# A change to a kernel

A Trainium2 kernel in raw Bass. Each change is traced through the code before it is run; then its result is given, and at the end why.

## The inputs

From the reference program:

~~~python
kernel_name = 'mk_seq_postln_d1_jaxref_r4_1cc643'
_drawn_inputs = setup_inputs
def setup_inputs(seed: int=0):
    np.random.seed(seed)
    _w = jnp.asarray
    def _L0_attn_setup():
        import jax, jax.numpy as jnp
        import numpy as np
        B, T, C = (4, 512, 256)
        H = 16
        D = C // H
        key = jax.random.key(seed)
        k1, k2, k3, k4, k5 = jax.random.split(key, 5)
        s = 0.02
        return {'x': jax.random.normal(k1, (B, T, C), dtype=jnp.float32), 'Wqkv': jax.random.normal(k2, (C, 3 * C), dtype=jnp.float32) * s, 'bqkv': jnp.zeros((3 * C,), dtype=jnp.float32), 'Wout': jax.random.normal(k3, (C, C), dtype=jnp.float32) * s, 'bout': jnp.zeros((C,), dtype=jnp.float32)}
    _L0_attn_in = _L0_attn_setup()
    def _L0_ffn_setup():
        import jax, jax.numpy as jnp
        import numpy as np
        D_IN, D_HID = (256, 1024)
        def _ternary(key, shape):
            return jax.random.randint(key, shape, -1, 2).astype(jnp.float32)
        def _tlin(x, w, s):
            return jnp.einsum('bsi,oi->bso', x, w) * s
        key = jax.random.key(seed)
        ks = jax.random.split(key, 12)
        inv = lambda fan: 1.0 / np.sqrt(fan).astype(np.float32)
        return {'x': jax.random.normal(ks[0], (4, 512, D_IN), dtype=jnp.float32), 'w1_w': _ternary(ks[1], (D_HID, D_IN)), 'w1_s': jax.random.uniform(ks[2], (D_HID,), dtype=jnp.float32) * inv(D_IN), 'w2_w': _ternary(ks[3], (D_HID, D_IN)), 'w2_s': jax.random.uniform(ks[4], (D_HID,), dtype=jnp.float32) * inv(D_IN), 'h1_w': _ternary(ks[5], (D_HID, D_HID)), 'h1_s': jax.random.uniform(ks[6], (D_HID,), dtype=jnp.float32) * inv(D_HID), 'h2_w': _ternary(ks[7], (D_HID, D_HID)), 'h2_s': jax.random.uniform(ks[8], (D_HID,), dtype=jnp.float32) * inv(D_HID), 'w3_w': _ternary(ks[9], (D_IN, D_HID)), 'w3_s': jax.random.uniform(ks[10], (D_IN,), dtype=jnp.float32) * inv(D_HID)}
    _L0_ffn_in = _L0_ffn_setup()
    _d = {'L0_attn_x': _L0_attn_in['x'], 'L0_attn_Wqkv': _L0_attn_in['Wqkv'], 'L0_attn_bqkv': _L0_attn_in['bqkv'], 'L0_attn_Wout': _L0_attn_in['Wout'], 'L0_attn_bout': _L0_attn_in['bout'], 'L0_ffn_w1_w': _L0_ffn_in['w1_w'], 'L0_ffn_w1_s': _L0_ffn_in['w1_s'], 'L0_ffn_w2_w': _L0_ffn_in['w2_w'], 'L0_ffn_w2_s': _L0_ffn_in['w2_s'], 'L0_ffn_h1_w': _L0_ffn_in['h1_w'], 'L0_ffn_h1_s': _L0_ffn_in['h1_s'], 'L0_ffn_h2_w': _L0_ffn_in['h2_w'], 'L0_ffn_h2_s': _L0_ffn_in['h2_s'], 'L0_ffn_w3_w': _L0_ffn_in['w3_w'], 'L0_ffn_w3_s': _L0_ffn_in['w3_s']}
    _x0 = _d['L0_attn_x']
    _d['L0_attn_x'] = jax.random.normal(jax.random.fold_in(jax.random.key(seed), 1), (16, 512, 256), dtype=_x0.dtype)
    del _x0
    return _d
def setup_inputs(seed=0):
    import zlib
    import numpy as np
    out = dict(_drawn_inputs(seed))
    spreads = {'L0_attn_bqkv': (0.0, 0.1), 'L0_attn_bout': (0.0, 0.1)}
    factors = {'L0_attn_Wqkv': 4.786,
     'L0_ffn_w1_w': 8.0,
     'L0_ffn_w1_s': 8.0,
     'L0_ffn_w2_w': 8.0,
     'L0_ffn_w2_s': 8.0,
     'L0_ffn_h1_w': 8.0,
     'L0_ffn_h1_s': 8.0,
     'L0_ffn_h2_w': 8.0,
     'L0_ffn_h2_s': 8.0,
     'L0_ffn_w3_w': 8.0,
     'L0_ffn_w3_s': 8.0}
    for name, (base, spread) in spreads.items():
        noise = np.random.default_rng([zlib.crc32(name.encode()), seed]).standard_normal(out[name].shape)
        drawn = base * np.exp(spread * noise) if base else spread * noise
        out[name] = jnp.asarray(drawn.astype(out[name].dtype))
    for name, factor in factors.items():
        out[name] = (out[name] * factor).astype(out[name].dtype)
    return out
~~~

## The kernel

This version passes the check below. Parts that the changes do not touch are left out, as marked.

~~~python
from contextlib import ExitStack
import numpy as np
import concourse.bass as bass
from concourse import mybir
F32 = mybir.dt.float32
F32R = mybir.dt.float32r
BF16 = mybir.dt.bfloat16
I32 = mybir.dt.int32
ACT = mybir.ActivationFunctionType
ALU = mybir.AluOpType
AX_X = mybir.AxisListType.X
P = 128
B, T, C = 16, 512, 256
H = 16
D = C // H
HID = 1024
SCALE = float(D) ** -0.5
# ... lines 18 to 20 left out
CB = C // P
KB = HID // P
TB = T // P
HALF = T // 2
# ... lines 25 to 32 stand in the diff
def plan_iteration():
# ... lines 34 to 96 stand in the diff
        n = 2 if kind == "den_turn" else 1 if (kind, off, args) in BANKED else 0
        for m in range(n):
            key = (kind, off, args + (m,)) if kind == "den_turn" else (kind, off, args)
# ... lines 100 to 102 left out
BANKS = ring_banks()
def steps_of(i):
    return [s for s in STEPS if i is None or 0 <= i + s[1] < B]
def over(nc, base, name, shape, dt):
    return nc.alloc_sbuf_tensor_at(name, shape, dt, offset=base)
def build(nc, x, xT, w_qk, w_v, w_out, w_ffn, cols_in, b_out, s3, out):
    with ExitStack() as ctx:
        def sb(name, shape, dt=F32):
            return ctx.enter_context(nc.sbuf_tensor(name, shape, dt))
        def psum(name, shape):
            return ctx.enter_context(nc.psum_tensor(name, shape, F32))
        def sem(name):
            return ctx.enter_context(nc.semaphore(name))
        def dram(name, shape):
            return nc.dram_tensor(name, shape, F32, kind="Internal").ap()
        W1 = sb("W1", [P, CB, HID], F32R)
        W2 = sb("W2", [P, CB, HID], F32R)
# ... lines 120 to 122 left out
        FFN = (W1, W2, H1, H2, W3)
        Wqk = sb("Wqk", [P, CB, NG, P])
        Wv = sb("Wv", [P, CB, C])
        Wout = sb("Wout", [P, CB, C])
        Qs = sb("Qs", [P, 2, PAIRS, T], F32R)
        Ks = sb("Ks", [P, 2, PAIRS, T], F32R)
        Vo = sb("Vo", [P, TB, H, VW])
# ... lines 130 to 156 stand in the diff
        b_tot = sb("b_tot", [P, C])
        s3b = sb("s3b", [P, C])
        cols = sb("cols", [P, 40])
        bqk_c, bv_c = cols[:, 0:NG], cols[:, 4:6]
# ... lines 161 to 167 stand in the diff
        lowmax = sb("lowmax", [P, 16])
        ones_c = sb("ones_c", [P, 1])
        flag = sb("flag", [1, 1], I32)
        pS = psum("pS", [P, 2, T])
        pM = psum("pM", [P, 2, T])
# ... lines 173 to 188 stand in the diff
        qk_lo, m_done, nm_lo_done, gated, ffn_full, h_lo = map(sem, ("qk_lo", "m_done", "nm_lo_done", "gated", "ffn_full", "h_lo"))
        x1_lo, rc_done, o_norm, ln1, ln2 = map(sem, ("x1_lo", "rc_done", "o_norm", "ln1", "ln2"))
        mask_done, x_lo, xr_ready, ln1_pow, ln2_pow = map(sem, ("mask_done", "x_lo", "xr_ready", "ln1_pow", "ln2_pow"))
# ... lines 192 to 198 stand in the diff
        def held(eng):
            eng.sem_inc(passed, 1)
        def pipeline(eng, body):
            for i in (-1, 0, 1, 2):
# ... lines 203 to 212 stand in the diff
            return T - kt * P
        def m_cols(t):
            return (t + 1) * P
        block = ctx.enter_context(nc.Block())
        @block.sync
        def _(sp):
# ... lines 219 to 224 stand in the diff
            sp.dma_start(s3b[:], s3.rearrange("(a n) -> a n", a=1).broadcast_to([P, C])).then_inc(params_in, 16)
            def move(i, steps):
# ... lines 227 to 235 stand in the diff
                        need(sp, ln1, b * LN1)
                        held(sp)
                        sp.dma_start(xr[:], x[bass.ds(b, 1)].rearrange("a (t p) c -> p (a t) c", p=P)).then_inc(x_in, 16)
# ... lines 239 to 273 stand in the diff
                        held(sp)
                        if g == 0:
                            need(sp, y_ready, b * 2)
                        held(sp)
                        for j in range(G):
                            at = 64 * (g % 2) + D * j
                            sp.dma_start(Oc[at:at + D, g // 2], Osb[32 * j:32 * j + D]).then_inc(o_moved, 16)
                        sp.dma_start(den_d[g * G:(g + 1) * G], Osb[D:P:32, :]).then_inc(o_moved, 16)
                    elif kind == "den":
# ... lines 283 to 289 stand in the diff
                        half, = a
                        sp.wait_ge(ln2, b * LN2 + 6 * half + 6)
# ... lines 292 to 294 left out
            for i in (-1, 0, 1, 2):
                move(i, steps_of(i))
                if i == -1:
                    sp.wait_ge(raw_in, 16 * len(FFN))
                    for w, r in zip(FFN, raw):
# ... lines 300 to 306 stand in the diff
        def _(pool):
            nc.gpsimd.memset(ident[:], 0.0).then_inc(consts, 1)
            nc.gpsimd.memset(mask[:], 0.0).then_inc(consts, 1)
            nc.gpsimd.memset(sel[:], 1.0).then_inc(consts, 1)
# ... lines 311 to 314 left out
            nc.gpsimd.affine_select(out=ident[:], in_=ident[:], compare_op=ALU.not_equal, fill=1.0, base=0,
                                    pattern=[[-1, P]], channel_multiplier=1).then_inc(consts, 1)
            tri = mask[:, T - P:T]
            nc.gpsimd.affine_select(out=tri, in_=tri, compare_op=ALU.is_ge, fill=NEG, base=0,
                                    pattern=[[-1, P]], channel_multiplier=1).then_inc(consts, 1)
# ... lines 320 to 341 stand in the diff
                            pool.wait_ge(setup_v, 4)
# ... lines 343 to 355 left out
        def _(act):
            for w, r in zip(w_ffn, raw):
                act.dma_start(r, w).then_inc(raw_in, 16)
            def work(i, steps):
                for kind, off, a in steps:
                    b = i + off
# ... lines 362 to 384 stand in the diff
                        kt, = a
                        act.wait_ge(v_ready, b * TB + kt + 1)
# ... lines 387 to 392 left out
                    elif kind == "o_out":
# ... lines 394 to 396 left out
                        if g == 0:
                            need(act, r_ready, b * CB)
                        nc.scalar.activation(Osb[:], pO[:], ACT.Copy).then_inc(o_out, 1)
# ... lines 400 to 446 stand in the diff
            dve.wait_ge(setup_t, 1)
            nc.vector.tensor_tensor(b_tot[:], pM[:, 0, 0:C], b_tot[:], ALU.add).then_inc(setup_v, 1)
            def weight_bits():
                dve.wait_ge(weights_in, 16 * len(FFN))
# ... lines 451 to 458 stand in the diff
                        done += 1
                        dve.wait_ge(setup_v, done)
                        nc.vector.tensor_reduce(lowmax[:, n:n + 1], low[:, 0:m], AX_X, ALU.max).then_inc(setup_v, 1)
# ... lines 462 to 467 left out
            def work(i, steps):
                for kind, off, a in steps:
                    b = i + off
# ... lines 471 to 489 stand in the diff
                        dve.wait_ge(qk_hi, b * NG + g + 1)
                        nc.vector.scalar_tensor_tensor(
                            out=c_lo[:], in0=ring[:, BANKS[kind, off, a]], scalar=bqk_c[:, g:g + 1],
                            in1=c_hi[:].bitcast(F32), op0=ALU.add, op1=ALU.subtract).then_inc(qk_lo, 1)
                    elif kind == "x1_turn":
                        c, = a
# ... lines 496 to 527 stand in the diff
                            nc.vector.tensor_tensor(Oc[:, m], Oc[:, m], ring[:, BANKS[kind, off, (m,)]],
                                                    ALU.mult).then_inc(o_norm, 1)
# ... lines 530 to 584 left out
            for i in (-1, 0, 1, 2):
                work(i, steps_of(i))
                if i == 0:
# ... lines 588 to 602 stand in the diff
                "y": lambda half: (ln1, LN1, 2 * half + 1),
                "x1_turn": lambda c: (x1_lo, CB, c + 1),
# ... lines 605 to 607 left out
            def iteration(i, steps, taken, general):
# ... lines 609 to 616 left out
                def parts(w, act):
                    return (w.bitcast(F32), act.bitcast(F32)) if general else (w, act)
                for kind, off, a in steps:
                    b = i + off
                    if kind == "exp":
# ... lines 622 to 652 stand in the diff
                        n = e_cols(kt)
                        if kt == 0:
# ... lines 655 to 694 left out
                    elif kind == "x1_turn":
                        c, = a
                        pe.wait_ge(ln1, (b + 1) * LN1)
                        to = bank(kind, off, a)
# ... lines 699 to 727 stand in the diff
                    elif kind == "ffn_out":
                        half, = a
# ... lines 730 to 736 stand in the diff
                                    mm = nc.tensor.matmul(to[:, t * C:(t + 1) * C], x_part, w,
                                                          start=(k == 0 and m == 0), stop=(k == KB - 1 and m == 1))
                        mm.then_inc(f_ready, 1)
                for n, (kind, off, a) in taken.items():
                    taken[n] = (kind, off - 1, a)
            def ffn_iterations(taken, general):
                for i in (1, 2):
# ... lines 744 to 761 stand in the diff
            has_low_bits = pe.value_load(flag[0:1, 0:1], min_val=0, max_val=1 << 20)
# ... lines 763 to 798 left out
~~~

## The check

Each version is built for the chip and then run in the instruction-level simulator with its race detector on. The run must end, and the outputs must be finite and agree with the reference within bounds. A version can fail by a data race, a semaphore race, a deadlock, NaN or inf, wrong values, a read of memory that it has not written, or a refusal by the build. The simulator fills memory that was never written with NaN and refuses most reads of bytes that still belong to an earlier tile.

## Change 1, to the kernel above

~~~diff
--- before.py
+++ after.py
@@ -25,8 +25,9 @@
 G = 4
 NG = H // G
 PAIRS = G // 2
-SROWS = 3 * D
-EROWS = SROWS + 2
+PARTS = 4
+SROWS = PARTS * D
+NM_ROWS = 32 + G
 VW = D + 1
 NP_BUF = 4
 MISC = 3
@@ -34,63 +35,81 @@
     steps = []
     def add(kind, off, *args):
         steps.append((kind, off, args))
-    late_hi = []
-    for g in range(NG):
-        maxes = [(g + 1, t, p) for t in reversed(range(TB)) for p in range(PAIRS)] if g + 1 < NG else []
+    def exps(g, between):
+        e = 0
         for kt in range(TB):
             for p in range(PAIRS):
                 add("exp", 0, g, kt, p)
-                for _ in range([2, 1, 1, 0][kt] if p == 0 else [1, 2, 1, 0][kt]):
-                    if maxes:
-                        add("max", 0, *maxes.pop(0))
-            if late_hi:
-                add("ffn_hi", -1, late_hi.pop(0))
+                steps.extend(between.get(e, []))
+                e += 1
             if kt:
                 add("pv", 0, g, kt - 1)
-        if g + 1 < NG:
-            add("neg_max", 0, g + 1)
-        if g == 0:
-            for c in range(CB):
-                add("x1_turn", -1, c)
-        add("gate", -1, 2 * g)
-        add("up", -1, 2 * g)
-        add("gate", -1, 2 * g + 1)
+    def last_pv(g):
         add("pv", 0, g, TB - 1)
         add("o_out", 0, g)
-        add("up", -1, 2 * g + 1)
-        late_hi = [2 * g, 2 * g + 1]
-        if g + 2 < NG:
-            add("stack", 0, g + 2)
-        if g == 2:
-            add("load_x", 0)
-            add("load_xT", 1)
-    for j in late_hi:
-        add("ffn_hi", -1, j)
+        if g != 2:
+            add("stack", 0 if g < 2 else 1, (g + 2) % NG)
+    def hidden(layer, off, half, after):
+        for j in range(KB):
+            add(layer, off, half, j)
+            steps.extend(after.get(j, []))
+    def maxes(off, g):
+        return [("max", off, (g, t, p)) for t in reversed(range(TB)) for p in range(PAIRS)]
+    def gated(off, half, first, at):
+        between = {}
+        for e, n in at:
+            between.setdefault(e, []).append(("gu", off, (half, n)))
+            if n:
+                between[e].append(("ffn_hi", off, (half, n - 1)))
+        for e, more in first.items():
+            between[e] = more + between.get(e, [])
+        return between
+    m = maxes(0, 1)
+    exps(0, {e: [m[e]] for e in range(4)})
+    add("h2", -2, 1, 0)
+    last_pv(0)
+    steps.append(m[4])
+    for j in range(1, KB):
+        add("h2", -2, 1, j)
+        steps.extend({1: [m[5]], 2: [m[6]], 3: [m[7]], 5: [("neg_max", 0, (1,))]}.get(j, []))
+    add("qk", 0, 3)
+    add("ffn_out", -2, 1)
+    add("ln1", -1)
+    add("load_xT", 1)
+    m = maxes(0, 2)
+    exps(1, gated(-1, 0, {0: [("x1_turn", -1, (0,))], 1: [("x1_turn", -1, (1,))], 2: [("ln2", -2, (1,))]},
+                  [(2, 0), (3, 1), (4, 2), (4, 3), (5, 4), (6, 5), (6, 6), (7, 7)]))
+    add("load_x", 0)
+    steps.append(m[0])
+    add("ffn_hi", -1, 0, KB - 1)
+    last_pv(1)
+    steps.extend([m[1], m[2]])
+    hidden("h1", -1, 0, {0: [m[3]], 1: [m[4]], 2: [m[5]], 3: [m[6]], 4: [m[7]], 5: [("neg_max", 0, (2,))]})
+    m = maxes(0, 3)
+    exps(2, {e: [m[e]] for e in range(4)})
+    add("h2", -1, 0, 0)
+    last_pv(2)
+    steps.append(m[4])
+    for j in range(1, KB):
+        add("h2", -1, 0, j)
+        steps.extend({1: [m[5]], 2: [m[6]], 3: [m[7], ("qk", 1, (0,)), ("stack", 1, (0,))], 5: [("neg_max", 0, (3,))]}.get(j, []))
+    add("qk", 1, 1)
+    add("ffn_out", -1, 0)
+    m = maxes(1, 0)
+    exps(3, gated(-1, 1, {2: [("ln2", -1, (0,))]},
+                  [(0, 0), (1, 1), (2, 2), (3, 3), (4, 4), (5, 5), (6, 6), (7, 7)]))
+    steps.append(m[0])
+    add("ffn_hi", -1, 1, KB - 1)
+    last_pv(3)
     add("den", 0)
-    extras = {
-        1: [("qk", 1, (0,))], 2: [("v", 1, (0,))], 3: [("v", 1, (1,))], 4: [("v", 1, (2,))],
-        5: [("qk", 1, (1,)), ("stack", 1, (0,))], 6: [("v", 1, (3,))],
-        8: [("den_turn", 0, ())], 9: [("qk", 1, (2,)), ("stack", 1, (1,))],
-        10: [("y", 0, (0,))], 11: [("y", 0, (1,))], 12: [("ln1_stats", 0, ())], 13: [("qk", 1, (3,))],
-        17: [("ffn_out", -1, (0,))], 19: [("ln2", -1, (0,))],
-        20: [("max", 1, (0, 3, 0))], 21: [("max", 1, (0, 3, 1))], 22: [("max", 1, (0, 2, 0))],
-        23: [("max", 1, (0, 2, 1))], 24: [("max", 1, (0, 1, 0))], 25: [("max", 1, (0, 1, 1))],
-        26: [("max", 1, (0, 0, 0))], 27: [("max", 1, (0, 0, 1))], 29: [("neg_max", 1, (0,))],
-    }
-    u = 0
-    for half in range(2):
-        for layer in ("h1", "h2"):
-            for j in range(KB):
-                add(layer, -1, half, j)
-                steps.extend(extras.get(u, []))
-                u += 1
-    add("ffn_out", -1, 1)
-    add("ln1", 0)
-    add("ln2", -1, 1)
+    add("qk", 1, 2)
+    hidden("h1", -1, 1, {0: [m[1], ("v", 1, (0,))], 1: [m[2], ("v", 1, (1,))], 2: [m[3], ("v", 1, (2,))],
+                         3: [m[4], m[5], ("v", 1, (3,))], 4: [m[6], m[7]], 5: [("neg_max", 1, (0,))],
+                         6: [("den_turn", 0, ())], 7: [("y", 0, (0,)), ("y", 0, (1,)), ("ln1_stats", 0, ())]})
     return steps
 STEPS = plan_iteration()
 BANKED = [s for s in STEPS if s[0] in
-          ("qk", "v", "gate", "up", "h1", "h2", "ffn_out", "y", "x1_turn", "neg_max")]
+          ("qk", "v", "gu", "h1", "h2", "ffn_out", "y", "x1_turn", "neg_max")]
 def ring_banks():
     at, banks = 0, {}
     for kind, off, args in STEPS:
@@ -130,27 +149,25 @@
         Osb = sb("Osb", [P, T])
         Oc = sb("Oc", [P, CB, T])
         low_at = nc.sbuf_base
-        Xhi = sb("Xhi", [P, KB, T], F32R)
-        low = over(nc, low_at, "low_bits", [P, KB * T], I32)
-        Xlo = sb("Xlo", [P, KB, T], F32R)
+        Xhi = sb("Xhi", [P, KB, HALF], F32R)
+        low = over(nc, low_at, "low_bits", [P, 2 * KB * HALF], I32)
+        Xlo = sb("Xlo", [P, KB, HALF], F32R)
+        Yhi = sb("Yhi", [P, KB, HALF], F32R)
+        Ylo = sb("Ylo", [P, KB, HALF], F32R)
         x1Thi = sb("x1Thi", [P, CB, T], F32R)
         x1Tlo = sb("x1Tlo", [P, CB, T], F32R)
-        full = sb("full", [P, 2, T])
+        full_g = sb("full_g", [P, 2, HALF])
+        full_h = sb("full_h", [P, 2, HALF])
         xr = sb("xr", [P, TB, C])
         x1 = sb("x1", [P, TB, C])
         z = sb("z", [P, 2, C])
-        py_at = nc.sbuf_base
         probs = sb("probs", [P, NP_BUF, 2, T])
-        Yhi = over(nc, py_at, "Yhi", [P, KB, HALF], F32R)
-        Ylo = over(nc, py_at + KB * HALF * 4, "Ylo", [P, KB, HALF], F32R)
-        ct_at = nc.sbuf_base
+        c_at = nc.sbuf_base
         c_hi = sb("c_hi", [P, T], F32R)
+        th = over(nc, c_at, "th", [P, 2, HALF], F32)
         c_lo = sb("c_lo", [P, T], F32R)
-        th = over(nc, ct_at, "th", [P, T], F32)
-        xn_at = nc.sbuf_base
         xTs = sb("xTs", [P, CB, T])
-        nm_hi = over(nc, xn_at, "nm_hi", [G, T], F32R)
-        nm_lo = over(nc, xn_at + T * 4, "nm_lo", [G, T], F32R)
+        nm = sb("nm", [NM_ROWS, T], F32R)
         mask = sb("mask", [P, T], BF16)
         ident = sb("ident", [P, P])
         sel = sb("sel", [H, CB, P])
@@ -161,7 +178,6 @@
         s1_c, s2_c, sh1_c, sh2_c = (cols[:, 8 * n:8 * n + 8] for n in (1, 2, 3, 4))
         mx = sb("mx", [P, TB, G])
         dn = sb("dn", [P, H * T // P])
-        rc = sb("rc", [P, H * T // P])
         st1, mv1, rs1 = sb("st1", [P, TB, 6]), sb("mv1", [P, TB, 2]), sb("rs1", [P, TB])
         st2, mv2, rs2 = sb("st2", [P, 2, 6]), sb("mv2", [P, 2, 2]), sb("rs2", [P, 2])
         minus_half = sb("minus_half", [P, TB])
@@ -173,16 +189,16 @@
         pO = psum("pO", [P, T])
         ring = psum("ring", [P, MISC, T])
         raw = [dram(f"raw{n}", w.shape) for n, w in enumerate(w_ffn)]
-        qk_d = dram("qk_d", [2, NG, P, T])
-        nm_d = dram("nm_d", [2, G, T])
+        qk_d = dram("qk_d", [NG, P, PARTS, T])
         den_d = dram("den_d", [H, T])
         rec_d = dram("rec_d", [H, T])
         xT_in, x_in, params_in, raw_in, weights_in = map(sem, ("xT_in", "x_in", "params_in", "raw_in", "weights_in"))
-        qk_saved, nm_saved, nm_in, o_moved = map(sem, ("qk_saved", "nm_saved", "nm_in", "o_moved"))
+        const_rows, osb_set = sem("const_rows"), sem("osb_set")
+        qk_saved, nm_in, o_moved = map(sem, ("qk_saved", "nm_in", "o_moved"))
         stack_in = [sem("stack_in0"), sem("stack_in1")]
         den_in, rec_saved, rec_in, stored = map(sem, ("den_in", "rec_saved", "rec_in", "stored"))
         qk_ready, v_ready, e_ready, m_ready, pv_done = map(sem, ("qk_ready", "v_ready", "e_ready", "m_ready", "pv_done"))
-        nt_ready, xt_ready, g_ready, u_ready, h_ready = map(sem, ("nt_ready", "xt_ready", "g_ready", "u_ready", "h_ready"))
+        nt_ready, xt_ready, gu_ready, h_ready = map(sem, ("nt_ready", "xt_ready", "gu_ready", "h_ready"))
         f_ready, y_ready, r_ready = map(sem, ("f_ready", "y_ready", "r_ready"))
         qk_hi, exp_done, tanh_done, x_hi, h_full = map(sem, ("qk_hi", "exp_done", "tanh_done", "x_hi", "h_full"))
         o_out, nm_hi_done, x1_hi, v_copied = map(sem, ("o_out", "nm_hi_done", "x1_hi", "v_copied"))
@@ -192,7 +208,8 @@
         consts, setup_v, setup_t, passed = map(sem, ("consts", "setup_v", "setup_t", "passed"))
         LN1, LN2 = 7, 12
         N_PARAMS = 6
-        N_CONSTS = 10
+        SAVES = 16 * 5
+        N_CONSTS = 9
         def need(eng, s, n):
             if not (isinstance(n, int) and n <= 0):
                 eng.wait_ge(s, n)
@@ -203,10 +220,11 @@
                 body(i, steps_of(i))
             with eng.Fori(3, B - 1) as i:
                 body(i, steps_of(None))
-            for i in (B - 1, B):
+            for i in (B - 1, B, B + 1):
                 body(i, steps_of(i))
         def e_of(g, kt, p):
             return (g * TB + kt) * PAIRS + p
+        HEADS = NG * TB * G
         def u_of(kind, half, j):
             return (2 * half + (kind == "h2")) * KB + j
         def e_cols(kt):
@@ -219,6 +237,9 @@
             sp.dma_start(Wqk[:], w_qk.rearrange("(c p) g n -> p c g n", p=P)).then_inc(params_in, 16)
             sp.dma_start(cols[:], cols_in).then_inc(params_in, 16)
             sp.dma_start(xTs[:], xT[0].rearrange("(c p) t -> p c t", p=P)).then_inc(xT_in, 16)
+            sp.wait_ge(osb_set, 2)
+            for g in range(NG):
+                sp.dma_start(qk_d[g, :, PARTS - 1], Osb[:]).then_inc(const_rows, 16)
             sp.dma_start(Wv[:], w_v.rearrange("(c p) n -> p c n", p=P)).then_inc(params_in, 16)
             sp.dma_start(Wout[:], w_out.rearrange("(c p) n -> p c n", p=P)).then_inc(params_in, 16)
             sp.dma_start(b_tot[:], b_out.rearrange("(a n) -> a n", a=1).broadcast_to([P, C])).then_inc(params_in, 16)
@@ -227,9 +248,7 @@
                 for kind, off, a in steps:
                     b = i + off
                     if kind == "load_xT" and not (isinstance(b, int) and b == 0):
-                        sp.wait_ge(v_ready, b * TB)
-                        held(sp)
-                        sp.wait_ge(nm_saved, b * (NG * 32))
+                        sp.wait_ge(qk_ready, b * NG)
                         held(sp)
                         sp.dma_start(xTs[:], xT[bass.ds(b, 1)].rearrange("a (c p) t -> p (a c) t", p=P)).then_inc(xT_in, 16)
                     elif kind == "load_x":
@@ -239,35 +258,28 @@
                     elif kind == "qk":
                         g, = a
                         sp.wait_ge(qk_lo, b * NG + g + 1)
-                        sp.dma_start(qk_d[0, g], c_hi[:].bitcast(F32)).then_inc(qk_saved, 16)
-                        sp.dma_start(qk_d[1, g], c_lo[:].bitcast(F32)).then_inc(qk_saved, 16)
+                        for part, src, rows in ((0, c_hi, slice(0, P)), (1, c_hi, slice(0, G * D)), (1, c_lo, slice(G * D, P)),
+                                                (2, c_lo, slice(0, G * D)), (2, c_hi, slice(G * D, P))):
+                            sp.dma_start(qk_d[g, rows, part], src[rows].bitcast(F32)).then_inc(qk_saved, 16)
                     elif kind == "stack":
                         g, = a
                         slot = g % 2
-                        sp.wait_ge(qk_saved, (b * NG + g + 1) * 32)
+                        sp.wait_ge(qk_saved, (b * NG + g + 1) * SAVES)
                         held(sp)
-                        need(sp, e_ready, b * (NG * TB * PAIRS) + (g - 1) * TB * PAIRS)
-                        if g == 0 and isinstance(b, int) and b == 0:
-                            sp.wait_ge(consts, N_CONSTS)
-                        if g == 1 and isinstance(b, int) and b == 0:
-                            sp.wait_ge(consts, N_CONSTS)
-                        for dst, qk, parts in ((Qs, 0, (0, 1, 0)), (Ks, 1, (0, 0, 1))):
-                            for s in range(2):
-                                for r, part in enumerate(parts):
-                                    rows = qk_d[part, g, qk * G * D:(qk + 1) * G * D].rearrange(
-                                        "(p s d) n -> s d p n", p=PAIRS, s=2)[s]
-                                    at = 64 * s + r * D
-                                    sp.dma_start(dst[at:at + D, slot].bitcast(F32), rows).then_inc(stack_in[slot], 16)
+                        need(sp, e_ready, b * HEADS + (g - 1) * TB * G)
+                        if g < 2 and isinstance(b, int) and b == 0:
+                            sp.wait_ge(const_rows, 16 * NG)
+                        held(sp)
+                        for dst, qk in ((Qs, 0), (Ks, 1)):
+                            rows = qk_d[g, qk * G * D:(qk + 1) * G * D].rearrange("(p s d) r n -> (s d r) p n", p=PAIRS, s=2)
+                            sp.dma_start(dst[:, slot].bitcast(F32), rows).then_inc(stack_in[slot], 16)
                     elif kind == "neg_max":
                         g, = a
                         sp.wait_ge(nm_lo_done, b * NG + g + 1)
-                        sp.dma_start(nm_d[0], nm_hi[:].bitcast(F32)).then_inc(nm_saved, 16)
-                        sp.dma_start(nm_d[1], nm_lo[:].bitcast(F32)).then_inc(nm_saved, 16)
-                        sp.wait_ge(nm_saved, (b * NG + g + 1) * 32)
-                        for s in range(2):
-                            at = 64 * s + SROWS
-                            sp.dma_start(Qs[at:at + 2, g % 2].bitcast(F32),
-                                         nm_d.rearrange("h (p s) n -> s h p n", s=2)[s]).then_inc(nm_in, 16)
+                        for j in range(G):
+                            at = 64 * (j % 2) + PARTS - 1
+                            sp.dma_start(Qs[at:at + PARTS + 1:PARTS, g % 2, j // 2].bitcast(F32),
+                                         nm[j:NM_ROWS:32].bitcast(F32)).then_inc(nm_in, 16)
                     elif kind == "o_out":
                         g, = a
                         sp.wait_ge(o_out, b * NG + g + 1)
@@ -283,7 +295,7 @@
                         sp.wait_ge(o_moved, (b + 1) * (NG * 80))
                         sp.dma_start(dn[:], den_d.rearrange("h (c n) -> (h c) n", n=H * T // P)).then_inc(den_in, 16)
                         sp.wait_ge(rc_done, b + 1)
-                        sp.dma_start(rec_d.rearrange("h (c n) -> (h c) n", n=H * T // P), rc[:]).then_inc(rec_saved, 16)
+                        sp.dma_start(rec_d.rearrange("h (c n) -> (h c) n", n=H * T // P), dn[:]).then_inc(rec_saved, 16)
                         sp.wait_ge(rec_saved, (b + 1) * 16)
                         sp.dma_start(Osb[0:H], rec_d).then_inc(rec_in, 16)
                     elif kind == "ln2":
@@ -300,7 +312,7 @@
                         sp.dma_start(w[:].bitcast(F32), r.rearrange("(k p) n -> p k n", p=P)).then_inc(weights_in, 16)
             with sp.Fori(3, B - 1) as i:
                 move(i, steps_of(None))
-            for i in (B - 1, B):
+            for i in (B - 1, B, B + 1):
                 move(i, steps_of(i))
             sp.wait_ge(stored, B * 32)
         @block.gpsimd
@@ -320,22 +332,21 @@
             heads = sel[:].rearrange("h c (e d) -> h (c e) d", d=D)
             nc.gpsimd.affine_select(out=heads, in_=heads, compare_op=ALU.is_equal, fill=0.0, base=0,
                                     pattern=[[-1, H], [0, D]], channel_multiplier=1).then_inc(consts, 1)
-            nc.gpsimd.memset(Ks[:].bitcast(F32), 1.0).then_inc(consts, 1)
             def work(i, steps):
                 for kind, off, a in steps:
                     b = i + off
                     if kind == "exp":
                         g, kt, p = a
                         e = e_of(g, kt, p)
-                        pool.wait_ge(exp_done, b * (NG * TB * PAIRS) + e + 1)
+                        pool.wait_ge(exp_done, b * HEADS + 2 * e + 2)
                         held(pool)
                         tri_p = probs[:, e % NP_BUF, :, 0:P]
                         nc.gpsimd.affine_select(out=tri_p, in_=tri_p, compare_op=ALU.is_ge, fill=0.0, base=0,
                                                 pattern=[[0, 2], [1, P]], channel_multiplier=-1).then_inc(mask_done, 1)
                     elif kind == "ffn_hi":
-                        j, = a
-                        pool.wait_ge(x_hi, b * KB + j + 1)
-                        nc.gpsimd.tensor_tensor(Xlo[:, j], full[:, j % 2], Xhi[:, j].bitcast(F32),
+                        half, j = a
+                        pool.wait_ge(x_hi, b * (2 * KB) + half * KB + j + 1)
+                        nc.gpsimd.tensor_tensor(Xlo[:, j], full_g[:, j % 2], Xhi[:, j].bitcast(F32),
                                                 ALU.subtract).then_inc(x_lo, 1)
                     elif kind == "load_x":
                         if isinstance(b, int) and b == 0:
@@ -362,23 +373,22 @@
                     if kind == "exp":
                         g, kt, p = a
                         e, n = e_of(g, kt, p), e_cols(kt)
-                        act.wait_ge(e_ready, b * (NG * TB * PAIRS) + e + 1)
                         need(act, pv_done, b * (NG * TB) + g * TB + kt - 1)
-                        nc.scalar.activation(probs[:, e % NP_BUF, :, 0:n], pS[:, :, 0:n], ACT.Exp,
-                                             scale=SCALE).then_inc(exp_done, 1)
+                        for s in range(2):
+                            act.wait_ge(e_ready, b * HEADS + 2 * e + s + 1)
+                            nc.scalar.activation(probs[:, e % NP_BUF, s, 0:n], pS[:, s, 0:n], ACT.Exp,
+                                                 scale=SCALE).then_inc(exp_done, 1)
                     elif kind == "neg_max":
                         g, = a
                         act.wait_ge(nt_ready, b * NG + g + 1)
-                        need(act, nm_saved, (b * NG + g) * 32)
-                        act.wait_ge(v_ready, (b + 1) * TB)
-                        nc.scalar.activation(nm_hi[:], ring[0:G, BANKS[kind, off, a]], ACT.Identity,
+                        need(act, nm_in, (b * NG + g) * 64)
+                        nc.scalar.activation(nm[:], ring[0:NM_ROWS, BANKS[kind, off, a]], ACT.Identity,
                                              scale=-1.0).then_inc(nm_hi_done, 1)
                     elif kind == "qk":
                         g, = a
                         act.wait_ge(qk_ready, b * NG + g + 1)
-                        need(act, qk_saved, (b * NG + g) * 32)
-                        if g == 0 and i is not None:
-                            need(act, ffn_full, (b - 1) * KB)
+                        need(act, qk_saved, (b * NG + g) * SAVES)
+                        need(act, ffn_full, (b - 2) * (2 * KB) + KB if g < 2 else (b - 1) * (2 * KB))
                         nc.scalar.activation(c_hi[:], ring[:, BANKS[kind, off, a]], ACT.Identity,
                                              bias=bqk_c[:, g:g + 1]).then_inc(qk_hi, 1)
                     elif kind == "v":
@@ -400,47 +410,47 @@
                     elif kind == "x1_turn":
                         c, = a
                         act.wait_ge(xt_ready, b * CB + c + 1)
-                        need(act, u_ready, b * KB)
+                        need(act, gu_ready, b * (2 * KB))
                         nc.scalar.activation(x1Thi[:, c], ring[:, BANKS[kind, off, a]], ACT.Copy).then_inc(x1_hi, 1)
-                    elif kind == "gate":
-                        j, = a
-                        act.wait_ge(g_ready, b * KB + j + 1)
-                        need(act, ffn_full, b * KB + j)
+                    elif kind == "gu":
+                        half, j = a
+                        n = half * KB + j
+                        act.wait_ge(gu_ready, b * (2 * KB) + n + 1)
+                        need(act, ffn_full, b * (2 * KB) + n - 1)
                         if j == 0:
-                            act.wait_ge(qk_saved, (b + 2 if not isinstance(b, int) else min(b + 2, B)) * (NG * 32))
-                        nc.scalar.activation(th[:], ring[:, BANKS[kind, off, a]], ACT.Tanh,
+                            groups = (b + 2) * NG + 2 * half
+                            act.wait_ge(qk_saved, (min(groups, B * NG) if isinstance(b, int) else groups) * SAVES)
+                        nc.scalar.activation(th[:, j % 2], ring[:, BANKS[kind, off, a], 0:HALF], ACT.Tanh,
                                              scale=s1_c[:, j:j + 1]).then_inc(tanh_done, 1)
                     elif kind == "ffn_hi":
-                        j, = a
-                        act.wait_ge(ffn_full, b * KB + j + 1)
-                        need(act, f_ready, b * 2)
-                        nc.scalar.activation(Xhi[:, j], full[:, j % 2], ACT.Copy).then_inc(x_hi, 1)
+                        half, j = a
+                        act.wait_ge(ffn_full, b * (2 * KB) + half * KB + j + 1)
+                        need(act, f_ready, b * 2 + half)
+                        nc.scalar.activation(Xhi[:, j], full_g[:, j % 2], ACT.Copy).then_inc(x_hi, 1)
                     elif kind in ("h1", "h2"):
                         half, j = a
                         u = u_of(kind, half, j)
                         act.wait_ge(h_ready, b * 32 + u + 1)
-                        if u < 2:
-                            act.wait_ge(x_lo, (b + 1) * KB)
-                        else:
-                            act.wait_ge(h_lo, b * 32 + u - 1)
-                        if u == 0:
-                            act.wait_ge(pv_done, (b + 2 if not isinstance(b, int) else min(b + 2, B)) * (NG * TB))
+                        need(act, h_lo, b * 32 + u - 1)
                         src = ring[:, BANKS[kind, off, a], 0:HALF]
                         if kind == "h1":
                             hi, sc = Yhi[:, j], sh1_c[:, j:j + 1]
                         else:
-                            hi, sc = Xhi[:, j, half * HALF:(half + 1) * HALF], sh2_c[:, j:j + 1]
+                            hi, sc = Xhi[:, j], sh2_c[:, j:j + 1]
                         nc.scalar.activation(hi, src, ACT.Gelu, scale=sc)
-                        nc.scalar.activation(full[:, u % 2, 0:HALF], src, ACT.Gelu, scale=sc).then_inc(h_full, 1)
+                        nc.scalar.activation(full_h[:, u % 2], src, ACT.Gelu, scale=sc).then_inc(h_full, 1)
             pipeline(act, work)
         @block.vector
         def _(dve):
-            nc.vector.memset(pO[:], 0.0).then_inc(setup_v, 1)
+            nc.vector.memset(Osb[0:G * D], 0.0).then_inc(osb_set, 1)
+            nc.vector.memset(Osb[G * D:P], 1.0).then_inc(osb_set, 1)
+            nc.vector.memset(pO[:], 0.0)
+            nc.vector.memset(ring[:], 0.0).then_inc(setup_v, 1)
             dve.wait_ge(params_in, 16 * N_PARAMS)
             dve.wait_ge(consts, N_CONSTS)
             nc.vector.tensor_scalar(s1_c, s1_c, 0.5, None, ALU.mult).then_inc(setup_v, 1)
             for c in range(CB):
-                spread = nc.vector.tensor_scalar(full[:, c, 0:P], ident[:], 0.0, bv_c[:, c:c + 1], ALU.mult, ALU.add)
+                spread = nc.vector.tensor_scalar(full_g[:, c, 0:P], ident[:], 0.0, bv_c[:, c:c + 1], ALU.mult, ALU.add)
             spread.then_inc(setup_v, 1)
             dve.wait_ge(setup_v, 3)
             nc.vector.tensor_tensor(s2_c, s2_c, s1_c, ALU.mult)
@@ -451,8 +461,8 @@
                 n, done = 0, 4
                 for w in FFN:
                     words = w[:].bitcast(I32).rearrange("p k n -> p (k n)")
-                    for at in range(0, words.shape[1], KB * T):
-                        m = min(KB * T, words.shape[1] - at)
+                    for at in range(0, words.shape[1], 2 * KB * HALF):
+                        m = min(2 * KB * HALF, words.shape[1] - at)
                         dve.wait_ge(setup_v, done)
                         nc.vector.tensor_scalar(low[:, 0:m], words[:, at:at + m], LOW_BITS, None,
                                                 ALU.bitwise_and).then_inc(setup_v, 1)
@@ -471,19 +481,20 @@
                     if kind == "max":
                         g, t, p = a
                         n = m_cols(t)
-                        dve.wait_ge(m_ready, b * (NG * TB * PAIRS) + (g * TB + TB - 1 - t) * PAIRS + p + 1)
+                        nth = b * HEADS + (g * TB + TB - 1 - t) * G + 2 * p
                         need(dve, nt_ready, b * NG + g)
-                        held(dve)
                         for s in range(2):
-                            rows = nc.vector.tensor_tensor_reduce(
+                            dve.wait_ge(m_ready, nth + s + 1)
+                            held(dve)
+                            nc.vector.tensor_tensor_reduce(
                                 pM[:, s, 0:n], pM[:, s, 0:n], mask[:, T - n:T], 1.0, NEG, ALU.add, ALU.max,
-                                mx[:, t, 2 * p + s:2 * p + s + 1])
-                        rows.then_inc(m_done, 1)
+                                mx[:, t, 2 * p + s:2 * p + s + 1]).then_inc(m_done, 1)
                     elif kind == "neg_max":
                         g, = a
                         dve.wait_ge(nm_hi_done, b * NG + g + 1)
                         nc.vector.scalar_tensor_tensor(
-                            out=nm_lo[:], in0=ring[0:G, BANKS[kind, off, a]], scalar=-1.0, in1=nm_hi[:].bitcast(F32),
+                            out=nm[32:NM_ROWS], in0=ring[32:NM_ROWS, BANKS[kind, off, a]], scalar=-1.0,
+                            in1=nm[32:NM_ROWS].bitcast(F32),
                             op0=ALU.mult, op1=ALU.subtract).then_inc(nm_lo_done, 1)
                     elif kind == "qk":
                         g, = a
@@ -496,32 +507,28 @@
                         dve.wait_ge(x1_hi, b * CB + c + 1)
                         nc.vector.tensor_tensor(x1Tlo[:, c], ring[:, BANKS[kind, off, a]], x1Thi[:, c].bitcast(F32),
                                                 ALU.subtract).then_inc(x1_lo, 1)
-                    elif kind == "up":
-                        j, = a
-                        dve.wait_ge(tanh_done, b * KB + j + 1)
-                        dve.wait_ge(u_ready, b * KB + j + 1)
-                        nc.vector.scalar_tensor_tensor(out=th[:], in0=th[:], scalar=1.0, in1=ring[:, BANKS[kind, off, a]],
+                    elif kind == "gu":
+                        half, j = a
+                        n = b * (2 * KB) + half * KB + j
+                        gate, up = (ring[:, BANKS[kind, off, a], m * HALF:(m + 1) * HALF] for m in range(2))
+                        dve.wait_ge(tanh_done, n + 1)
+                        nc.vector.scalar_tensor_tensor(out=th[:, j % 2], in0=th[:, j % 2], scalar=1.0, in1=up,
                                                        op0=ALU.add, op1=ALU.mult).then_inc(gated, 1)
-                        dve.wait_ge(gated, b * KB + j + 1)
-                        if j >= 2:
-                            dve.wait_ge(x_lo, b * KB + j - 1)
-                        nc.vector.scalar_tensor_tensor(out=full[:, j % 2], in0=ring[:, BANKS["gate", off, a]],
-                                                       scalar=s2_c[:, j:j + 1], in1=th[:],
+                        dve.wait_ge(gated, n + 1)
+                        need(dve, x_lo, n - 1)
+                        nc.vector.scalar_tensor_tensor(out=full_g[:, j % 2], in0=gate,
+                                                       scalar=s2_c[:, j:j + 1], in1=th[:, j % 2],
                                                        op0=ALU.mult, op1=ALU.mult).then_inc(ffn_full, 1)
                     elif kind in ("h1", "h2"):
                         half, j = a
                         u = u_of(kind, half, j)
                         dve.wait_ge(h_full, b * 32 + u + 1)
-                        if kind == "h1":
-                            hi, lo = Yhi[:, j], Ylo[:, j]
-                        else:
-                            hi, lo = (X[:, j, half * HALF:(half + 1) * HALF] for X in (Xhi, Xlo))
-                        nc.vector.tensor_tensor(lo, full[:, u % 2, 0:HALF], hi.bitcast(F32),
-                                                ALU.subtract).then_inc(h_lo, 1)
+                        hi, lo = (Yhi[:, j], Ylo[:, j]) if kind == "h1" else (Xhi[:, j], Xlo[:, j])
+                        nc.vector.tensor_tensor(lo, full_h[:, u % 2], hi.bitcast(F32), ALU.subtract).then_inc(h_lo, 1)
                     elif kind == "den":
                         dve.wait_ge(den_in, (b + 1) * 16)
                         need(dve, rec_saved, b * 16)
-                        nc.vector.reciprocal(rc[:], dn[:]).then_inc(rc_done, 1)
+                        nc.vector.reciprocal(dn[:], dn[:]).then_inc(rc_done, 1)
                     elif kind == "den_turn":
                         for m in range(CB):
                             dve.wait_ge(r_ready, b * CB + m + 1)
@@ -588,15 +595,14 @@
                     weight_bits()
             with dve.Fori(3, B - 1) as i:
                 work(i, steps_of(None))
-            for i in (B - 1, B):
+            for i in (B - 1, B, B + 1):
                 work(i, steps_of(i))
         @block.tensor
         def _(pe):
             RELEASE = {
                 "qk": lambda g: (qk_lo, NG, g + 1),
                 "v": lambda kt: (v_copied, TB, kt + 1),
-                "gate": lambda j: (ffn_full, KB, j + 1),
-                "up": lambda j: (gated, KB, j + 1),
+                "gu": lambda half, j: (ffn_full, 2 * KB, half * KB + j + 1),
                 "h1": lambda half, j: (h_full, 32, u_of("h1", half, j) + 1),
                 "h2": lambda half, j: (h_full, 32, u_of("h2", half, j) + 1),
                 "ffn_out": lambda half: (ln2, LN2, 6 * half + 1),
@@ -622,31 +628,31 @@
                         g, kt, p = a
                         n, slot = e_cols(kt), g % 2
                         if kt == 0 and p == 0:
-                            pe.wait_ge(nm_in, (b * NG + g + 1) * 32)
-                        need(pe, exp_done, b * (NG * TB * PAIRS) + e_of(g, kt, p))
+                            pe.wait_ge(nm_in, (b * NG + g + 1) * 64)
                         for s in range(2):
-                            rows = slice(64 * s, 64 * s + EROWS)
-                            mm = nc.tensor.matmul(pS[:, s, 0:n], Ks[rows, slot, p, kt * P:(kt + 1) * P],
-                                                  Qs[rows, slot, p, kt * P:T], start=True, stop=True)
-                        mm.then_inc(e_ready, 1)
+                            need(pe, exp_done, b * HEADS + 2 * e_of(g, kt, p) + s - 1)
+                            rows = slice(SROWS * s, SROWS * (s + 1))
+                            nc.tensor.matmul(pS[:, s, 0:n], Ks[rows, slot, p, kt * P:(kt + 1) * P],
+                                             Qs[rows, slot, p, kt * P:T], start=True, stop=True).then_inc(e_ready, 1)
                     elif kind == "max":
                         g, t, p = a
                         n, slot = m_cols(t), g % 2
-                        nth = b * (NG * TB * PAIRS) + (g * TB + TB - 1 - t) * PAIRS + p
+                        nth = b * HEADS + (g * TB + TB - 1 - t) * G + 2 * p
                         if t == TB - 1 and p == 0:
-                            pe.wait_ge(stack_in[slot], (b * 2 + g // 2 + 1) * 192)
-                        need(pe, m_done, nth)
+                            pe.wait_ge(stack_in[slot], (b * 2 + g // 2 + 1) * 32)
                         for s in range(2):
-                            rows = slice(64 * s, 64 * s + SROWS)
-                            mm = nc.tensor.matmul(pM[:, s, 0:n], Qs[rows, slot, p, t * P:(t + 1) * P],
-                                                  Ks[rows, slot, p, 0:n], start=True, stop=True)
-                        mm.then_inc(m_ready, 1)
+                            need(pe, m_done, nth + s - 1)
+                            rows = slice(SROWS * s, SROWS * (s + 1))
+                            nc.tensor.matmul(pM[:, s, 0:n], Qs[rows, slot, p, t * P:(t + 1) * P],
+                                             Ks[rows, slot, p, 0:n], start=True, stop=True).then_inc(m_ready, 1)
                     elif kind == "neg_max":
                         g, = a
-                        pe.wait_ge(m_done, b * (NG * TB * PAIRS) + (g + 1) * TB * PAIRS)
+                        pe.wait_ge(m_done, b * HEADS + (g + 1) * TB * G)
                         to = bank(kind, off, a)
                         for t in range(TB):
-                            mm = nc.tensor.transpose(to[0:G, t * P:(t + 1) * P], mx[:, t], ident[:])
+                            for at in (0, 32):
+                                mm = nc.tensor.matmul(to[at:at + G, t * P:(t + 1) * P], mx[:, t], ident[:],
+                                                      start=True, stop=True)
                         mm.then_inc(nt_ready, 1)
                     elif kind == "pv":
                         g, kt = a
@@ -699,29 +705,30 @@
                         for t in range(TB):
                             mm = nc.tensor.transpose(to[:, t * P:(t + 1) * P], x1[:, t, c * P:(c + 1) * P], ident[:])
                         mm.then_inc(xt_ready, 1)
-                    elif kind in ("gate", "up"):
-                        j, = a
-                        W, done = (W1, g_ready) if kind == "gate" else (W2, u_ready)
+                    elif kind == "gu":
+                        half, j = a
                         pe.wait_ge(x1_lo, (b + 1) * CB)
+                        tok = slice(half * HALF, (half + 1) * HALF)
                         to = bank(kind, off, a)
-                        for c in range(CB):
-                            for X in (x1Thi, x1Tlo):
-                                w, x_part = parts(W[:, c, j * P:(j + 1) * P], X[:, c])
-                                mm = nc.tensor.matmul(to, w, x_part, start=(c == 0 and X is x1Thi),
-                                                      stop=(c == CB - 1 and X is x1Tlo))
-                        mm.then_inc(done, 1)
+                        for n, W in enumerate((W1, W2)):
+                            for c in range(CB):
+                                for X in (x1Thi, x1Tlo):
+                                    w, x_part = parts(W[:, c, j * P:(j + 1) * P], X[:, c, tok])
+                                    mm = nc.tensor.matmul(to[:, n * HALF:(n + 1) * HALF], w, x_part,
+                                                          start=(c == 0 and X is x1Thi),
+                                                          stop=(c == CB - 1 and X is x1Tlo))
+                        mm.then_inc(gu_ready, 1)
                     elif kind in ("h1", "h2"):
                         half, j = a
                         W, src = (H1, (Xhi, Xlo)) if kind == "h1" else (H2, (Yhi, Ylo))
-                        tok = slice(half * HALF, (half + 1) * HALF) if kind == "h1" else slice(0, HALF)
                         if kind == "h1":
-                            pe.wait_ge(x_lo, (b + 1) * KB)
+                            pe.wait_ge(x_lo, b * (2 * KB) + (half + 1) * KB)
                         else:
                             pe.wait_ge(h_lo, b * 32 + half * 16 + KB)
                         to = bank(kind, off, a)[:, 0:HALF]
                         for k in range(KB):
                             for m, X in enumerate(src):
-                                w, x_part = parts(W[:, k, j * P:(j + 1) * P], X[:, k, tok])
+                                w, x_part = parts(W[:, k, j * P:(j + 1) * P], X[:, k])
                                 mm = nc.tensor.matmul(to, w, x_part, start=(k == 0 and m == 0),
                                                       stop=(k == KB - 1 and m == 1))
                         mm.then_inc(h_ready, 1)
@@ -730,7 +737,7 @@
                         pe.wait_ge(h_lo, b * 32 + half * 16 + 2 * KB)
                         to = bank(kind, off, a)
                         for t in range(2):
-                            tok = slice((2 * half + t) * P, (2 * half + t + 1) * P)
+                            tok = slice(t * P, (t + 1) * P)
                             for k in range(KB):
                                 for m, X in enumerate((Xhi, Xlo)):
                                     w, x_part = parts(W3[:, k], X[:, k, tok])
@@ -744,18 +751,18 @@
                     iteration(i, steps_of(i), taken, general)
                 with pe.Fori(3, B - 1) as i:
                     iteration(i, steps_of(None), taken, general)
-                for i in (B - 1, B):
+                for i in (B - 1, B, B + 1):
                     iteration(i, steps_of(i), taken, general)
             pe.wait_ge(params_in, 16 * N_PARAMS)
             pe.wait_ge(setup_v, 3)
             for c in range(CB):
-                mm = nc.tensor.matmul(pM[:, 0, 0:C], full[:, c, 0:P], Wout[:, c], start=(c == 0), stop=(c == CB - 1))
+                mm = nc.tensor.matmul(pM[:, 0, 0:C], full_g[:, c, 0:P], Wout[:, c], start=(c == 0), stop=(c == CB - 1))
             mm.then_inc(setup_t, 1)
             pe.wait_ge(setup_v, 4)
             taken = {}
             for i in (-1, 0):
                 iteration(i, steps_of(i), taken, False)
-            chunks = sum(-(-w.shape[1] * w.shape[2] // (KB * T)) for w in FFN)
+            chunks = sum(-(-w.shape[1] * w.shape[2] // (2 * KB * HALF)) for w in FFN)
             pe.wait_ge(setup_v, 4 + 2 * chunks + 1)
             nc.tensor.matmul(pM[0:1, 0, 0:1], lowmax[:, 15:16], ones_c[:], start=True, stop=True).then_inc(setup_t, 1)
             pe.wait_ge(setup_v, 4 + 2 * chunks + 2)
~~~

### Trace

1. Diff in order.
 - `SROWS` goes from 48 to 64, with `PARTS = 4` and `NM_ROWS = 36`.
 - `plan_iteration` is rewritten: FFN work reaches offset -2, and `gu` replaces `gate` and `up`.
 - Buffers: X becomes half-width, Y no longer overlays `probs`, `full` splits in two, `th` overlays `c_hi`, `nm` is new, `rc` goes.
 - `qk_d` becomes [4,128,4,512]. `const_rows`, `osb_set` and `gu_ready` arrive; `nm_saved`, `g_ready` and `u_ready` go.
 - `i = B+1` is added to the epilogues.
 - SP: constants, `load_xT`, five saves per group, stack, `neg_max`, `den`. Pool: `exp`, `ffn_hi`.
 - ACT, DVE and PE: per-bank counts, `gu`, halved tokens, the `nm` layout, the `ring` memset.

2. Stack layout. Is Q·K still the three-term product? Part 0 is hi/hi. Part 1 has Q hi and K lo. Part 2 has Q lo and K hi. The dropped term is lo·lo, as before. Part 3 comes from `Osb`: rows 0:64 are 0 (Q) and 64:128 are 1 (K). `"(p s d) r n -> (s d r) p n"` gives row 64s+4d+r, with s stride 16·4·512, d stride 4·512 and r stride 512, so 128 rows of uniform step. Constant rows are 3, 7, ... in each half. `neg_max` writes rows 3 and 7 of half j%2 in pair j//2, and K holds 1 there. The algebra holds.

3. Who writes part 3 first? DVE memsets `Osb` with two increments, SP waits `osb_set` 2 and issues four DMAs. The first stacks wait `const_rows` 64, the full total. The first ACT overwrite of `Osb` depends on those stacks through PE. Covered.

4. Saves and stack counts. Five DMAs add 80 and the stack waits (4b+g+1)·80. The next group's `c_hi` write waits (4b+g)·80, so increments of two groups never mix. `stack_in` gains 32 per stack and PE waits (2b+g//2+1)·32. Slot reuse waits `e_ready` 64b+16(g-1): for g=2, 16, which is all of group 0; for g=0, group 2 of the batch before; for g=1, group 3. The new batch's save into `qk_d[g]` follows a PE `qk` issued after the maxes that waited for the old stack. No open DRAM reuse.

5. `nm`. PE puts `mx` transposed at rows 0:4 and 32:36. ACT reads rows 0:36; rows 4:32 are covered by the new `ring` memset. ACT negates into `nm`, then DVE subtracts at partitions 32:36, leaving hi at 0:4 and lo at 32:36. `nm[j:36:32]` picks j and j+32 (3 and 35 last). Four DMAs make 64; ACT waits (4b+g)·64 and PE (4b+g+1)·64. All maxes are finished before Qs rows are replaced, since PE waited `m_done`. Outputs start at partitions 0 and 32, legal column tiles.

6. Per-bank score counts. For `exp`, PE waits 64b+2e+s-1, so entry 2e+s-2, the last user of bank s, is done. ACT waits +s+1 and Pool 2e+2. For `max`, nth+s-1 does the same for `pM`; the last nth of a group is 16g+14, s=1 makes 16g+16, and `neg_max` waits 16(g+1). The pv wait lines are left out; `mask_done`, still one per exp, is unchanged.

7. `plan_iteration`. The max lists use indices 0 to 7 once each: group 1 at e=0..3, then 4, 5, 6, 7; batch b+1 group 0 uses 0, then 1, 2, 3, 4+5, 6+7. FFN order is h2(i-2,1), ffn_out, gu(i-1,0), h1, h2, ffn_out, gu(i-1,1), h1. The counter u runs 0..31 in that order. At i=17 only offset -2 survives, giving b=15; at i=2 every kind is present before the loop fixes `taken`.

8. `th` over `c_hi`, both 2 KiB. Before gu half 0 of b=i-1, the saved groups are 4(i+1) = (b+2)·4; before half 1, qk(1,0) and qk(1,1) add 2. The loop's last i=14 asks for 62, under 64; the epilogue uses `min`. In reverse, qk(i+1, g<2) waits (i-1)·16+8 and g=2 waits 16i. qk(i,3) waits (i-1)·16, which is gu through batch i-2. All match the plan and none waits on later work.

9. X, Y and full buffers. `ffn_hi` waits `f_ready` 2b+half, so the preceding ffn_out has read Xhi and Xlo. Writes of h2 into X wait `h_ready`, behind all h1 matmuls in PE order; the Trainium skill states that matmuls complete in program order. `full_h` waits `h_lo` at u-1, releasing entry u-2; `full_g` waits `x_lo` n-1 likewise; `th[j%2]` waits `ffn_full` n-1. Y no longer shares bytes with `probs`, so the dropped `pv_done` wait guarded nothing that remains.

10. `gu` bank. Gate columns finish before up starts in the same bank. The Trainium skill's PSUM page says a first matmul clears bits over the bank and leaves data, so gate survives. DVE reads after `tanh_done`, and release is `ffn_full`.

11. Ring order and deadlock. The third bank after ffn_out(-2,1) goes to gu(…,0) at e=2, where ln2(-2,1) stands first; after ffn_out(-1,0) it goes to gu 2 at e=2, again behind ln2(-1,0). x1_turn follows `ln1(-1)`. SP in `den` waits DVE's reciprocal, which has no later SP dependency. The in-place `dn` is next loaded after SP waited `rec_saved`.

12. `load_xT(1)` waits `qk_ready` 4(i+1); qk(i,3) is the last reader of `xTs`, and v(i) precedes it on PE. `nm` has left those bytes, so the `nm_saved` and `v_ready` waits are unneeded. Does ln2(-2,1) read an `x1` already replaced by ln1(-1)? The old order also put ln1 of the next batch between ffn_out and ln2 of half 1. The DVE bodies are left out, but the new relative order ffn_out, ln1, ln2 is the same.

13. Space, in KiB: FFN weights 88, other weights 8, Qs+Ks 16, Vo 4.25, Osb+Oc 6, X+Y 32, x1T 8, full 4, xr+x1+z 10, probs 16, c 4, xTs 4, nm 2, mask 1, ident 0.5, sel 1, b_tot+s3b 2. That is 206.75 KiB = 211,712 bytes. The small tiles add 784, about 928 if padded to 32. The total is near 212,640 against about 212,800 (about 208 KiB). It fits narrowly, if the unprinted weight shapes are as their loads imply. `low` spans exactly Xhi and Xlo.

14. DVE's `pO` memset has no increment, but the `ring` memset behind it on the same strict FIFO does, and PE waits past it.

15. Weighing: no fault was found on a certain or possible schedule. The riskiest new access is `th` over `c_hi`, closed by the `qk_saved` wait with `groups = (b + 2) * NG + 2 * half` and by the two-way `ffn_full` wait. Remaining doubt lies in the narrow SBUF total and the unprinted ln and pv bodies. The forecast is a pass.

Verdict before the run: it passes the check (chance of passing: 79 in 100).

### Result

The version passed the check.

## Why change 1 passed

A near version deadlocked:

~~~text
DeadlockException: Deadlock detected!
simulate(): machine quiescent with 42 timeline(s) still parked — deadlock:
  core 0 I-1596: parked on SemWait { wait: SyncWait { sync_type: semaphore, id: 107, ant_name: Some("qk_saved"), wait_mode: sem_ge_imm, wait_value: Some(80), wait_reg: None }, receive_overhead_ns: 8 }
  core 0 I-4144: parked on SemWait { wait: SyncWait { sync_type: semaphore, id: 128, ant_name: Some("qk_hi"), wait_mode: sem_ge_imm, wait_value: Some(2), wait_reg: None }, receive_overhead_ns: 7 }
[cut]
~~~

From that version to this one:

~~~diff
--- before.py
+++ after.py
@@ -48,8 +48,6 @@
         add("pv", 0, g, TB - 1)
         add("o_out", 0, g)
-        if g + 2 < NG:
-            add("stack", 0, g + 2)
-        else:
-            add("stack", 1, g - 2)
+        if g != 2:
+            add("stack", 0 if g < 2 else 1, (g + 2) % NG)
     def hidden(layer, off, half, after):
         for j in range(KB):
@@ -95,5 +93,5 @@
     for j in range(1, KB):
         add("h2", -1, 0, j)
-        steps.extend({1: [m[5]], 2: [m[6]], 3: [m[7], ("qk", 1, (0,))], 5: [("neg_max", 0, (3,))]}.get(j, []))
+        steps.extend({1: [m[5]], 2: [m[6]], 3: [m[7], ("qk", 1, (0,)), ("stack", 1, (0,))], 5: [("neg_max", 0, (3,))]}.get(j, []))
     add("qk", 1, 1)
     add("ffn_out", -1, 0)
~~~

The easiest place to break is the order of steps on SP. Under `stack`, SP runs `sp.wait_ge(qk_saved, (b * NG + g + 1) * SAVES)`. The only increments of `qk_saved` come from DMAs that SP itself issues in its `qk` step, so `qk` of a group must stand before its `stack`.

In the near version, `else: add("stack", 1, g - 2)` put the next batch's group 0 stack straight after `o_out` of group 2. Its `("qk", 1, (0,))` came only after the fourth h2 step. At i = -1 that is batch 0: SP waits for 80, and the five saves that would give 80 stand behind that wait. ACT's `qk` for group 1 also needs 80, so DVE never sees `qk_hi` reach 2. The message prints both values. I-1596 is SP's or ACT's wait; the message does not say which.

Here `if g != 2:` skips that place, and `("qk", 1, (0,)), ("stack", 1, (0,))` stand in order. Group 1's stack comes from `last_pv(3)`, after `add("qk", 1, 1)`. The stacks of groups 2 and 3 follow `qk` steps from the previous iteration and from `add("qk", 0, 3)`. The rule comes from the code: an engine's wait cannot be met by a DMA that the same engine issues later. The message agrees.

The trace in hindsight. The forecast was right, but no step tested the place where the near version broke. Step 4 checked the values 80 and (4b+g+1)·80, yet did not set the position of each `stack` against its `qk` in SP's order. Step 11 took up deadlock only for the ring banks and `den`. Steps 8 and 11 close the two-way `c_hi`/`th` waits and the bank order, and those recount correctly. One wording is off: step 15 calls `th` over `c_hi` a new access, but the old code already placed `th` at `ct_at`, the offset of `c_hi`; only its two halves and its waits are new. The result settles the narrow SBUF total of step 13: the build accepted it. It also supports step 12 and the pv waits of step 6, both of which rested on left-out bodies, in the simulator only; a run on the chip is not run.

To carry over. When a hand-written step plan is reordered, check for each engine that every wait on a semaphore fed by that engine's own DMAs comes after the step that issues them, starting with the first prologue trip.
